# A change to a kernel

A Trainium2 kernel in raw Bass. Each change is traced through the code before it is run; then its result is given, and at the end why.

## The inputs

From the reference program:

~~~python
kernel_name = 'mk_decoder_postln_d1_seqx_r8_c48b53'
~~~

The reference program's inputs, by name, type and shape:

~~~text
x: float32 [64, 64, 256]
ctx_2048: float32 [64, 64, 256]
itok_BxS_0_1023: int32 [64, 64]
L0_attn_Wq: float32 [256, 2048]
L0_attn_Wk: float32 [256, 2048]
L0_attn_Wv: float32 [256, 2048]
L0_attn_Wproj: float32 [2048, 256]
L0_attn_q_rms_w: float32 [128]
L0_attn_k_rms_w: float32 [128]
L0_attn_subln_w: float32 [128]
L0_xattn_W_kvc: float32 [256, 64]
L0_xattn_W_dq: float32 [256, 96]
L0_xattn_W_uq: float32 [96, 2048]
L0_xattn_W_qr: float32 [96, 1024]
L0_xattn_W_uk: float32 [64, 2048]
L0_xattn_W_kr: float32 [64, 64]
L0_xattn_W_uv: float32 [64, 2048]
L0_xattn_W_o: float32 [2048, 256]
L0_ffn_w_gate: float32 [1024, 256]
L0_ffn_w_up: float32 [1024, 256]
L0_ffn_w_down: float32 [256, 1024]
~~~

## The kernel

This version passes the check below. Parts that the changes do not touch are left out, as marked.

~~~python
import concourse.bass as bass
from concourse import mybir
from concourse.alu_op_type import AluOpType as ALU
from contextlib import ExitStack
F32 = mybir.dt.float32
BF16 = mybir.dt.bfloat16
I32 = mybir.dt.int32
ACT = mybir.ActivationFunctionType
AX = mybir.AxisListType.X
P = 128
B, T, C = 64, 64, 256
TOK = B * T
H, D = 16, 128
CC = C // P
TILE = 512
NT = TOK // TILE
PB = TILE // P
HT = TILE // 2
NB = TOK // P
BT = TILE // T
KVC, QC, R = 64, 96, 64
HP = H // 2
DFF = 1024
FC = DFF // P
EPS = 1e-5
SCALE = (D + R) ** -0.5
NEG = -1e30
EXP_LN = "natural_log_exp_and_others"
LOOKBACK = 8
WCOLS = 3 * CC * D + C
MAGIC = 12582912.0
PASSES = ((0, 0), (0, 1), (1, 0))
def wait(eng, sem, count):
    if not isinstance(count, int) or count > 0:
        eng.wait_ge(sem, count)
def high(tile, rows, lo, hi):
    return tile[rows, lo:hi].bitcast(BF16)[:, 1::2]
def high_of(tile, i):
    return tile[:, i, :].bitcast(BF16)[:, 1::2]
def slots(eng, slot, heads, inner=NT, lags=4, peel_last=False):
    last = heads * inner
    for j in range(inner):
        slot(0, j, j, lambda lag: lag <= j)
    looped = heads - 1 if peel_last else heads
    if looped > 1:
        with eng.Fori(1, looped) as h:
            for j in range(inner):
                slot(h, j, h * inner + j, lambda lag: True)
    for n in range(looped * inner, last):
        slot(heads - 1, n - looped * inner, n, lambda lag: True)
    for j in range(lags - 1):
        slot(heads, j, last + j, lambda lag: lag > j)
def at(tile, i):
    return tile[:, i] if isinstance(i, int) else tile[:, bass.ds(i, 1)].squeeze(1)
def build(nc, a, out):
    ctx = ExitStack()
    with ctx:
        def sem(name):
            return ctx.enter_context(nc.semaphore(name))
        def sb(name, shape, dt, where=ctx):
            return where.enter_context(nc.sbuf_tensor(name, shape, dt))
        X = sb("X", [P, NB, C], F32)
        ident = sb("ident", [P, P], F32)
        eps_col = sb("eps_col", [P, 1], F32)
        late = cross_weights(a, sem, sb)
        norm1, norm2 = (Norm(nc, X, eps_col, sem, sb, tag) for tag in ("ln1", "ln2"))
        with ExitStack() as part:
            self_attention(nc, a, X, norm1, ident, eps_col, late, sem, lambda n, s, d: sb(n, s, d, part), part)
        with ExitStack() as part:
            cross_attention(nc, a, X, norm1, norm2, ident, late, sem, lambda n, s, d: sb(n, s, d, part), part)
        with ExitStack() as part:
            feed_forward(nc, a, X, norm2, eps_col, ident, late, out, sem, lambda n, s, d: sb(n, s, d, part), part)
def self_attention(nc, a, X, norm, ident, eps_col, late, sem, sb, part):
    xT = sb("xT", [P, 2, CC, TOK], BF16)
    W = sb("W", [P, 2, 2, WCOLS], BF16)
    x_stage = late["x_stage"]
    w_stage = sb("w_stage", [P, WCOLS], F32)
    bias = sb("bias", [P, H, T], F32)
    qkw = sb("qkw", [P, 4], F32)
    ones = sb("ones", [P, T], BF16)
    eps_qy = sb("eps_qy", [P, 2, 2 * PB], F32)
    q_sq, k_sq, y_sq = sb("q_sq", [P, TILE], F32), sb("k_sq", [P, TILE], F32), sb("y_sq", [P, TILE], F32)
    q_sql, k_sql, y_sql = sb("q_sql", [P, TILE], BF16), sb("k_sql", [P, TILE], BF16), sb("y_sql", [P, TILE], BF16)
    q, ql = sb("q", [P, 2, TILE], F32), sb("ql", [P, 2, TILE], BF16)
    kh, kl = sb("k_hi", [P, 2, TILE], BF16), sb("k_lo", [P, 2, TILE], BF16)
    rk = sb("rk", [P, 2, HT], F32)
    y, yl = sb("y", [P, TILE], F32), sb("yl", [P, TILE], BF16)
    v, vl = sb("v", [P, 4, TILE], F32), sb("vl", [P, 4, TILE], BF16)
    scores, probs = sb("scores", [P, PB, T], F32), sb("probs", [P, PB, T], F32)
    pth, ptl = sb("pth", [P, HT], BF16), sb("ptl", [P, HT], BF16)
    ntop, total = sb("ntop", [P, PB], F32), sb("total", [P, PB], F32)
# ... lines 92 to 100 stand in the diff
    s_q, s_k, s_v, s_s, s_pt, s_y, s_proj = (sem("a_" + n) for n in ("q", "k", "v", "s", "pt", "y", "proj"))
    s_qss, s_kss, s_yss = sem("a_qss"), sem("a_kss"), sem("a_yss")
    s_qsq, s_ksq, s_ysq = sem("a_qsq"), sem("a_ksq"), sem("a_ysq")
    s_qsql, s_ksql, s_ysql = sem("a_qsql"), sem("a_ksql"), sem("a_ysql")
    s_kln, s_rk, s_srk, s_mean, s_rln, s_r = (sem("a_" + n) for n in ("kln", "rk", "srk", "mean", "rln", "r"))
    s_qe, s_ke, s_ve, s_ye, s_pte = (sem("a_" + n) for n in ("qe", "ke", "ve", "ye", "pte"))
# ... lines 107 to 112 stand in the diff
    STEPS = HL * NT
    def weight(parity, z, i, c):
        return W[:, parity, z, (i * CC + c) * D:(i * CC + c + 1) * D]
    def next_head(g, j):
        last = isinstance(g, int) and HL * g + j // NT + 1 == H
        return HL * g + j // NT + 1 if j % NT in W_AT and not last else None
    with nc.Block() as block:
        @block.sync
        def _(sp):
            xsrc = a["xT"].rearrange("(c p) t -> p c t", p=P)
            def load_x(i):
                sp.dma_start(x_stage[:, i % 2], xsrc[:, :, i * TILE:(i + 1) * TILE]).then_inc(s_xld[i % 2], 16)
# ... lines 125 to 130 stand in the diff
                sp.dma_start(qkw[:, k:k + 1], a["L0_attn_" + n].rearrange("(p o) -> p o", o=1)).then_inc(s_const, 16)
            sp.dma_start(ident[:, :], a["ident"]).then_inc(s_const, 16)
            load_x(1)
            sp.dma_start(bias[:, :, :], a["bias"].rearrange("p (h n) -> p h n", h=H)).then_inc(s_biasld, 16)
            sp.wait_ge(s_wlo, 2)
# ... lines 136 to 145 stand in the diff
            for i in range(2):
                sp.wait_ge(s_xlo, NT - 1 + i)
                sp.dma_start(x_stage[:, i % 2], csrc[:, :, i * TILE:(i + 1) * TILE]).then_inc(late["s_ctx"][i % 2], 16)
            with sp.Fori(2, H) as h:
                sp.wait_ge(s_wlo, 2 * h)
                load_w(h)
        @block.tensor
        def _(pe):
            def project(dst, i, parity, tok):
                last = None
                for c in range(CC):
                    for k, (u, z) in enumerate(PASSES):
                        last = nc.tensor.matmul(dst[:, :], weight(parity, u, i, c), xT[:, z, c, tok],
                                                start=(c == 0 and k == 0), stop=(c == CC - 1 and k == 2))
                return last
            def row_square_sums(col, sq, low):
# ... lines 162 to 168 stand in the diff
                tok = slice(t * TILE, (t + 1) * TILE)
                if has(0):
# ... lines 171 to 183 stand in the diff
                                last = nc.tensor.matmul(svP[:, b * D:(b + 1) * D],
                                                        xT[:, u, c, t * TILE + b * P:t * TILE + (b + 1) * P], weight(parity, z, 2, c),
                                                        start=(c == 0 and i == 0), stop=(c == CC - 1 and i == 2))
                    last.then_inc(s_v, 1)
# ... lines 188 to 193 stand in the diff
                    wait(pe, s_ye, n - 2)
                    for m in range(PB // 2):
                        last = nc.tensor.transpose(pyP[:, m * P:(m + 1) * P], probs[:, 2 * m:2 * m + 2, :].rearrange("q i k -> q (i k)"), ident[:, :])
                    last.then_inc(s_pt, 1)
                if has(3):
                    wait(pe, s_yl, n - 2)
                    wait(pe, s_acc, n - 3)
                    for b in range(PB):
                        for i, (u, z) in enumerate(PASSES):
                            y_part = high(y, slice(None), b * P, (b + 1) * P) if u == 0 else yl[:, b * P:(b + 1) * P]
                            last = nc.tensor.matmul(projP[:, b * C:(b + 1) * C], y_part, W[:, (j - 3) // NT % 2, z, 3 * CC * D:],
                                                    start=(i == 0), stop=(i == 2))
                    last.then_inc(s_proj, 1)
# ... lines 207 to 219 stand in the diff
                    s = (j - 1) % 2
                    wait(pe, s_ql, n)
                    wait(pe, s_kl, n)
                    wait(pe, s_ve, n + 1 if has(0) else n)
                    wait(pe, s_bias, n - 1)
                    q_parts, k_parts = (high_of(q, s), ql[:, s, :]), (kh[:, s, :], kl[:, s, :])
                    for i in range(PB):
                        for k, (u, z) in enumerate(PASSES):
                            for p in range(2):
                                own = slice(p * HT + i * T, p * HT + (i + 1) * T)
                                last = nc.tensor.matmul(svP[p * T:(p + 1) * T, i * T:(i + 1) * T], q_parts[u][:, own], k_parts[z][:, own],
                                                        start=(k == 0), stop=(k == 2))
                    last.then_inc(s_s, 1)
                if has(2):
                    s = (j - 2) % 4
                    wait(pe, s_ptl, n - 1)
                    wait(pe, s_vl, n - 1)
                    p_parts = (pth, ptl)
                    for m in range(PB // 2):
                        for p in range(2):
                            d = slice((2 * p + m) * D, (2 * p + m + 1) * D)
                            col = slice(m * P + p * T, m * P + (p + 1) * T)
                            for k, (u, z) in enumerate(PASSES):
                                for half in range(2):
                                    rows = slice(half * T, (half + 1) * T)
                                    v_part = high(v[:, s, :], rows, d.start, d.stop) if u == 0 else vl[rows, s, d]
                                    last = nc.tensor.matmul(pyP[:, half * TILE + col.start:half * TILE + col.stop], v_part, p_parts[z][rows, col],
                                                            start=(k == 0), stop=(k == 2))
                    last.then_inc(s_y, 1)
            pe.wait_ge(s_init, 1)
            pe.wait_ge(s_const, 4 * 16)
            slots(pe, slot, H // HL, STEPS, peel_last=True)
        @block.scalar
        def _(act):
            def high_x(i):
                act.wait_ge(s_xld[i % 2], 16 * (i // 2 + 1))
                nc.scalar.activation(xT[:, 0, :, i * TILE:(i + 1) * TILE], x_stage[:, i % 2], ACT.Copy).then_inc(s_xhi, 1)
            def high_w(h, parity, part_):
                cols = slice(part_ * WP, (part_ + 1) * WP)
                if part_ == 0:
                    wait(act, s_wsc, h + 1)
                nc.scalar.activation(W[:, parity, 0, cols], w_stage[:, cols], ACT.Copy).then_inc(s_whi, 1)
            def slot(g, j, n, has):
                if has(3):
                    wait(act, s_y, n - 2)
                    wait(act, s_yss, n - 3)
                    by_pair = pyP[:, :].rearrange("d (e x) -> d e x", e=2)[:, :, 0:HT].rearrange("d e (m n) -> d m e n", m=PB // 2)
                    nc.scalar.activation(y_sq[:, :].rearrange("d (m e n) -> d m e n", m=PB // 2, e=2), by_pair, ACT.Square).then_inc(s_ysq, 1)
                    wait(act, s_proj, n - 3)
                    nc.scalar.activation(y[:, :].rearrange("d (m e n) -> d m e n", m=PB // 2, e=2), by_pair, ACT.Copy).then_inc(s_ye, 1)
# ... lines 270 to 276 stand in the diff
                if has(2):
                    wait(act, s_top, n - 1)
                    wait(act, s_pt, n - 2)
                    wait(act, s_eps, n - 2)
                    for b in range(PB):
                        last = nc.scalar.activation(probs[:, b, :], scores[:, b, :], ACT.Exp, bias=ntop[:, b:b + 1], accum_out=total[:, b:b + 1])
                    last.then_inc(s_exp, 1)
                if has(0):
                    wait(act, s_k, n + 1)
# ... lines 286 to 292 stand in the diff
                    wait(act, s_bias, n - 1 if has(2) else n - 2)
                    wait(act, s_acc, n - 3)
                    nc.scalar.activation(r[:, cols], mean_sq[:, cols], ACT.Ln).then_inc(s_rln, 1)
                    wait(act, s_rln, n)
                    nc.scalar.activation(r[:, cols], r[:, cols], ACT.Exp, scale=-0.5).then_inc(s_r, 1)
                if has(2):
                    wait(act, s_pt, n - 1)
                    wait(act, s_y, n - 2)
                    nc.scalar.activation(pth[:, :], pyP[:, 0:HT], ACT.Copy).then_inc(s_pte, 1)
                if has(0):
                    wait(act, s_s, n - 1)
# ... lines 304 to 310 stand in the diff
                    if h is not None:
                        wait(act, s_proj, NT * (h - 1))
                        high_w(h, (j // NT + 1) % 2, W_AT.index(j % NT))
            nc.scalar.preload_act_table_set(EXP_LN)
            act.wait_ge(s_init, 1)
            high_x(0)
            high_w(0, 0, 0)
            high_w(0, 0, 1)
            act.wait_ge(s_qkw, 1)
            slots(act, slot, H // HL, STEPS, peel_last=True)
        @block.vector
        def _(dve):
            def low_x(i):
                dve.wait_ge(s_xhi, i + 1)
                nc.vector.tensor_tensor(xT[:, 1, :, i * TILE:(i + 1) * TILE], x_stage[:, i % 2], xT[:, 0, :, i * TILE:(i + 1) * TILE],
                                        ALU.subtract).then_inc(s_xlo, 1)
            def scale_w(h):
                wait(dve, s_wld, 16 * (h + 1))
                wp = w_stage[:, 3 * CC * D:]
                nc.vector.tensor_scalar(wp, wp, qkw[:, 2:3], None, ALU.mult).then_inc(s_wsc, 1)
            def mask_of(i):
                m = late["mask"][:, i * BT:(i + 1) * BT, :]
                dve.wait_ge(late["s_square"], 2 * i + 2)
                nc.vector.tensor_scalar(m, m, (LOOKBACK / 2) ** 2, NEG, ALU.is_gt, ALU.mult)
            def slot(g, j, n, has):
                if has(2):
                    row = at(bias, HL * g + (j - 2) // NT)
                    if isinstance(n, int) and n == 2:
                        dve.wait_ge(s_biasld, 16)
                    wait(dve, s_s, n - 1)
                    wait(dve, s_rk, n - 1)
                    nc.vector.tensor_tensor(svP[:, 0:HT], svP[:, 0:HT], rk[:, j % 2, :], ALU.mult).then_inc(s_srk, 1)
                    wait(dve, s_srk, n - 1)
                    wait(dve, s_r, n - 1)
                    wait(dve, s_exp, n - 2)
                    for b in range(PB):
                        last = nc.vector.scalar_tensor_tensor(scores[:, b, :], svP[:, b * T:(b + 1) * T], r[:, b:b + 1], row, ALU.mult, ALU.add)
                    last.then_inc(s_bias, 1)
                    wait(dve, s_bias, n - 1)
# ... lines 350 to 357 stand in the diff
                    for b in range(PB):
                        acc = X[:, jj * PB + b, :]
                        last = nc.vector.scalar_tensor_tensor(acc, projP[:, b * C:(b + 1) * C], r[:, PB + b:PB + b + 1], acc, ALU.mult, ALU.add)
                    last.then_inc(s_acc, 1)
                    if isinstance(n, int) and n - 4 >= (H - 1) * NT:
                        wait(dve, s_acc, n - 3)
                        for b in range(PB):
                            norm.statistics(jj * PB + b)
                if has(2):
                    wait(dve, s_exp, n - 1)
                    wait(dve, s_mean, n - 1)
                    nc.vector.scalar_tensor_tensor(eps_qy[:, j % 2, PB:2 * PB], total[:, :], EPS, total[:, :], ALU.mult, ALU.mult).then_inc(s_eps, 1)
                if has(0):
                    wait(dve, s_v, n + 1)
                    wait(dve, s_y, n - 3)
                    nc.vector.tensor_copy(v[:, j % 4, :], svP[:, :]).then_inc(s_ve, 1)
                if has(1) or has(3):
# ... lines 375 to 385 stand in the diff
                        low_x(j + 1)
                if has(2):
                    wait(dve, s_pte, n - 1)
                    wait(dve, s_y, n - 2)
                    nc.vector.tensor_tensor(ptl[:, :], pyP[:, 0:HT], pth[:, :], ALU.subtract).then_inc(s_ptl, 1)
                if has(0):
                    s = j % 2
                    wait(dve, s_ke, n + 1)
                    wait(dve, s_s, n - 1)
                    nc.vector.scalar_tensor_tensor(kl[:, s, :], kP[:, :], qkw[:, 3:4], kh[:, s, :], ALU.mult, ALU.subtract).then_inc(s_kl, 1)
                    h = next_head(g, j)
                    if h is not None and j % NT == W_AT[0]:
                        scale_w(h)
                if has(0) and isinstance(n, int) and n == j:
                    if j == MASK_AT - 1:
                        dve.wait_ge(late["s_seg"], 3 * 16)
                        nc.vector.tensor_copy(late["segf"][:, :], late["seg"][:, :]).then_inc(late["s_segf"], 1)
                    if MASK_AT < j <= MASK_AT + NT:
                        mask_of(j - MASK_AT - 1)
            nc.vector.memset(ones[:, :], 1.0)
            nc.vector.memset(eps_qy[:, :, :], EPS)
            nc.vector.memset(eps_col[:, :], EPS).then_inc(s_init, 1)
            low_x(0)
            dve.wait_ge(s_const, 4 * 16)
            nc.vector.scalar_tensor_tensor(qkw[:, 3:4], qkw[:, 0:1], D ** -0.5, qkw[:, 1:2],
                                           ALU.mult, ALU.mult).then_inc(s_qkw, 1)
            scale_w(0)
            dve.wait_ge(s_qkw, 1)
            slots(dve, slot, H // HL, STEPS, lags=5, peel_last=True)
        @block.gpsimd
        def _(pool):
            def low_part(dst, src):
                return nc.gpsimd.tensor_tensor(dst[:, :], src[:, :], high(src, slice(None), 0, TILE), ALU.subtract)
            def low_w(h, parity, part_):
                cols = slice(part_ * WP, (part_ + 1) * WP)
                wait(pool, s_whi, 2 * h + part_ + 1)
                nc.gpsimd.tensor_tensor(W[:, parity, 1, cols], w_stage[:, cols], W[:, parity, 0, cols], ALU.subtract).then_inc(s_wlo, 1)
            def square_of_tile(i):
                segf, keys, s_square = late["segf"], late["keys"], late["s_square"]
                m = late["mask"][:, i * BT:(i + 1) * BT, :]
                pool.wait_ge(late["s_segf"], 1)
                nc.gpsimd.tensor_tensor(m, segf[:, i * BT:(i + 1) * BT].unsqueeze(2).to_broadcast([P, BT, T]),
                                        keys[:, :].unsqueeze(1).to_broadcast([P, BT, T]), ALU.subtract).then_inc(s_square, 1)
                pool.wait_ge(s_square, 2 * i + 1)
                nc.gpsimd.tensor_tensor(m, m, m, ALU.mult).then_inc(s_square, 1)
            def slot(g, j, n, has):
                if has(3):
                    wait(pool, s_ysq, n - 2)
                    wait(pool, s_yss, n - 3)
                    low_part(y_sql, y_sq).then_inc(s_ysql, 1)
                    wait(pool, s_ye, n - 2)
                    wait(pool, s_proj, n - 3)
                    low_part(yl, y).then_inc(s_yl, 1)
                if has(0):
                    wait(pool, s_qsq, n + 1)
                    wait(pool, s_qss, n)
                    low_part(q_sql, q_sq).then_inc(s_qsql, 1)
                    wait(pool, s_ksq, n + 1)
                    wait(pool, s_kss, n)
                    low_part(k_sql, k_sq).then_inc(s_ksql, 1)
                    wait(pool, s_qe, n + 1)
                    wait(pool, s_s, n - 1)
                    nc.gpsimd.tensor_tensor(ql[:, j % 2, :], q[:, j % 2, :], high_of(q, j % 2), ALU.subtract).then_inc(s_ql, 1)
                    wait(pool, s_ve, n + 1)
                    wait(pool, s_y, n - 3)
                    nc.gpsimd.tensor_tensor(vl[:, j % 4, :], v[:, j % 4, :], high_of(v, j % 4), ALU.subtract).then_inc(s_vl, 1)
                    h = next_head(g, j)
                    if h is not None:
                        low_w(h, (j // NT + 1) % 2, W_AT.index(j % NT))
                    if isinstance(n, int) and n == j and MASK_AT <= j < MASK_AT + NT:
                        square_of_tile(j - MASK_AT)
            low_w(0, 0, 0)
            low_w(0, 0, 1)
            slots(pool, slot, H // HL, STEPS, peel_last=True)
class Norm:
    def __init__(self, nc, X, eps_col, sem, sb, tag):
        self.nc, self.X, self.eps_col = nc, X, eps_col
        self.stats = sb(tag + "_stats", [P, NB, 6], F32)
        self.mean, self.var = sb(tag + "_mean", [P, NB], F32), sb(tag + "_var", [P, NB], F32)
        self.gap, self.rstd, self.shift = (sb(f"{tag}_{n}", [P, NB], F32) for n in ("gap", "rstd", "shift"))
        self.s_stats, self.s_small, self.s_ln, self.s_rstd, self.s_shift = (sem(f"{tag}_{n}") for n in ("stats", "small", "ln", "rstd", "shift"))
    def statistics(self, block):
        return self.nc.vector.bn_stats(at(self.stats, block), at(self.X, block)).then_inc(self.s_stats, 1)
# ... lines 469 to 479 left out
    def roots(self, act):
        act.wait_ge(self.s_small, 6)
        self.nc.scalar.activation(self.rstd[:, :], self.var[:, :], ACT.Ln, bias=self.eps_col[:, :]).then_inc(self.s_ln, 1)
        act.wait_ge(self.s_ln, 1)
        self.nc.scalar.activation(self.rstd[:, :], self.rstd[:, :], ACT.Exp, scale=-0.5).then_inc(self.s_rstd, 1)
# ... lines 485 to 487 left out
    def by_vector(self, block):
        x = self.X[:, block, :]
        return self.nc.vector.tensor_scalar(x, x, self.mean[:, block:block + 1], self.rstd[:, block:block + 1], ALU.subtract, ALU.mult)
    def by_scalar(self, block):
        x = self.X[:, block, :]
        return self.nc.scalar.activation(x, x, ACT.Identity, bias=self.shift[:, block:block + 1], scale=self.rstd[:, block:block + 1])
def cross_weights(a, sem, sb):
    x_stage = sb("x_stage", [P, 2, CC, TILE], F32)
    okv = sb("okv", [P, H * (C + 2 * KVC)], F32)
    wo = okv[:, 0:H * C].rearrange("p (h n) -> p h n", h=H)
    ukT = okv[:, H * C:H * (C + KVC)].rearrange("p (h n) -> p h n", h=H)
    uvT = okv[:, H * (C + KVC):].rearrange("p (h n) -> p h n", h=H)
    uqT = sb("uqT", [P, H, QC], F32)
    qr, qrs = sb("qr", [QC, H * R], F32), sb("qrs", [QC, H * R], F32)
# ... lines 502 to 516 left out
def prepare_cross(nc, a, norm, ident, late, sem, own, qc, kh, KV, WQ, WB):
    X = norm.X
# ... lines 519 to 522 left out
    def ps(name, n=TILE):
        return own.enter_context(nc.psum_tensor(name, [P, n], F32))
# ... lines 525 to 530 left out
    kvP, tkP, krP, qcP = ps("kvP"), ps("tkP"), ps("krP"), ps("qcP")
    xtP = ps("xtP", CC * TILE)
    foldP = [ps("fold0"), ps("fold1")]
# ... lines 534 to 553 left out
    with nc.Block() as block:
        @block.sync
        def _(sp):
            src = a["ctxT"].rearrange("(c p) t -> p c t", p=P)
            for i in range(2, NT):
                sp.wait_ge(s_clo, i - 1)
                sp.dma_start(stage[:, i % 2], src[:, :, i * TILE:(i + 1) * TILE]).then_inc(s_ctx[i % 2], 16)
        @block.tensor
        def _(pe):
            pe.wait_ge(s_ld, late["weights"])
            for k in range(SLOTS):
# ... lines 565 to 578 left out
                if 0 <= m < NT:
                    pe.wait_ge(s_norm, m + 1)
                    wait(pe, s_xlo, m)
                    for c in range(CC):
                        for b in range(PB):
                            last = nc.tensor.transpose(xtP[:, c * TILE + b * P:c * TILE + (b + 1) * P],
                                                       X[:, m * PB + b, c * P:(c + 1) * P], ident[:, :])
# ... lines 586 to 614 left out
        def _(act):
            act.wait_ge(s_ld, late["weights"])
            norm.roots(act)
            for k in range(SLOTS):
                t, e, m = k - 1, k - 2, k - LAG_X
                if k < NT:
                    act.wait_ge(s_ctx[k % 2], 16 * (k // 2 + 1))
                    wait(act, s_tk, k - 1)
                    nc.scalar.activation(ctxT[:, k % 2, 0], stage[:, k % 2], ACT.Copy).then_inc(s_chi, 1)
                for i in plain_of_slot.get(k, ()):
                    src, dst = plain[i]
                    nc.scalar.activation(dst(0), src, ACT.Copy).then_inc(s_phi, 1)
                if 0 <= e < NT:
                    act.wait_ge(s_turn, e + 1)
                    wait(act, s_rope, e)
                    nc.scalar.activation(turned_lo[:, :], turned[R:P, :], ACT.Copy).then_inc(s_turn_lo, 1)
                if 0 <= m - 1 < NT:
                    act.wait_ge(s_qc, m)
                    nc.scalar.activation(qc[0:QC, 0, (m - 1) * TILE:m * TILE], qcP[0:QC, :], ACT.Copy).then_inc(s_qhi, 1)
                if 0 <= e < NT:
                    act.wait_ge(s_rope, e + 1)
                    nc.scalar.activation(kh[:, 0, e * TILE:(e + 1) * TILE], kf[:, e % 2, :], ACT.Copy).then_inc(s_khi, 1)
                if 0 <= m < NT:
                    act.wait_ge(s_xt, m + 1)
                    wait(act, s_qc, m - 1)
                    nc.scalar.activation(x1T[:, m % 2, 0], xtP[:, :].rearrange("p (c t) -> p c t", c=CC), ACT.Copy).then_inc(s_xhi, 1)
                if 0 <= t < NT:
                    act.wait_ge(s_kv, t + 1)
                    wait(act, s_klo, t - 1)
                    nc.scalar.activation(kf[0:KVC, t % 2, :], kvP[0:KVC, :], ACT.Copy).then_inc(s_kf, 1)
                    act.wait_ge(s_tk, t + 1)
                    tk = tkP[:, 0:PB * KVC].rearrange("p (b k) -> p b k", b=PB)
                    nc.scalar.activation(KV[0:T, t * PB:(t + 1) * PB, 0:KVC], tk[0:T], ACT.Copy)
                    nc.scalar.activation(KV[T:P, t * PB:(t + 1) * PB, KVC:P], tk[T:P], ACT.Copy).then_inc(s_KV, 1)
                if k < len(folds):
                    act.wait_ge(s_fold, k + 1)
                    nc.scalar.activation(fold_dst(k, 0), fold_src(k), ACT.Copy).then_inc(s_fhi, 1)
        @block.vector
        def _(dve):
            norm.moments(dve)
            dve.wait_ge(norm.s_rstd, 1)
            for k in range(SLOTS):
# ... lines 657 to 670 left out
                if 0 <= m - 1 < NT:
                    tok = slice((m - 1) * TILE, m * TILE)
                    dve.wait_ge(s_qhi, m)
                    nc.vector.tensor_tensor(qc[0:QC, 1, tok], qcP[0:QC, :], qc[0:QC, 0, tok], ALU.subtract).then_inc(s_qlo, 1)
# ... lines 675 to 707 left out
def cross_attention(nc, a, X, norm, next_norm, ident, late, sem, sb, part):
# ... lines 709 to 725 left out
    def ps(name, n=TILE):
        return part.enter_context(nc.psum_tensor(name, [P, n], F32))
    qP = [ps("xq0"), ps("xq1"), ps("xq2")]
    sP, ptP, oP = ps("xsP"), ps("xptP"), ps("xoP")
    projP = ps("xprojP", PB * C)
    s_q, s_s, s_pt, s_o, s_proj = (sem("c_" + n) for n in ("q", "s", "pt", "o", "proj"))
    s_lat, s_rot, s_qh, s_ql, s_bias, s_top, s_exp, s_inv, s_norm = (sem("c_" + n) for n in ("lat", "rot", "qh", "ql", "bias", "top", "exp", "inv", "norm"))
    s_pte, s_oe, s_ol, s_acc = (sem("c_" + n) for n in ("pte", "oe", "ol", "acc"))
    with nc.Block() as block:
        @block.sync
        def _(sp):
            for k, name in enumerate(("wgT", "wuT", "wdT")):
                cols = CC * DFF
                src = a[name].rearrange("(c p) n -> p c n", p=P)
                dst = late["okv"][:, k * cols:(k + 1) * cols].rearrange("p (c n) -> p c n", n=src.shape[2])
                sp.dma_start(dst, src).then_inc(late["s_ffn"], 16)
        @block.tensor
        def _(pe):
            def slot(g, j, n, has):
                if has(2):
# ... lines 746 to 749 left out
                    for b in range(BT):
                        key = slice(jj * TILE + b * T, jj * TILE + (b + 1) * T)
# ... lines 752 to 755 left out
                if has(0):
                    wait(pe, s_lat, n)
                    wait(pe, s_rot, n)
                    for k in range(3):
                        for i, (u, z) in enumerate(PASSES):
                            last = nc.tensor.matmul(qP[k][:, :], at(WQ[:, u, :, k], g), qc[:, z, j * TILE:(j + 1) * TILE],
                                                    start=(i == 0), stop=(i == 2))
                        last.then_inc(s_q, 1)
# ... lines 764 to 776 left out
                if has(5):
# ... lines 778 to 780 left out
                    for b in range(PB):
                        for i, (u, z) in enumerate(PASSES):
                            o_part = high(oT, slice(None), b * P, (b + 1) * P) if u == 0 else oTl[:, b * P:(b + 1) * P]
# ... lines 784 to 787 left out
        def _(act):
            def slot(g, j, n, has):
                if has(5):
# ... lines 791 to 794 left out
                    for i in range(2):
                        for par in range(2):
                            last = nc.scalar.activation(dst[i * KVC:(i + 1) * KVC, :, par, :], src[par * KVC:(par + 1) * KVC, :, i, :], ACT.Copy)
                    last.then_inc(s_oe, 1)
                if has(0):
                    wait(act, s_q, 3 * n + 1)
                    wait(act, s_s, n - 1)
                    for i in range(2):
                        last = nc.scalar.activation(qh[0:KVC, j % 2, :, i, :], qP[0][i * KVC:(i + 1) * KVC, :].rearrange("p (b t) -> p b t", b=BT),
                                                    ACT.Copy, scale=SCALE)
                    last.then_inc(s_lat, 1)
                if has(2):
# ... lines 807 to 810 left out
                    for b in range(BT):
                        last = nc.scalar.activation(probs[:, s, b, :], scores[:, b, :], ACT.Exp, bias=ntop[:, b:b + 1], accum_out=total[:, b:b + 1])
                    last.then_inc(s_exp, 1)
                if has(3):
                    wait(act, s_pt, n - 2)
                    wait(act, s_o, n - 3)
                    nc.scalar.activation(probsT[:, :], ptP[:, :], ACT.Copy).then_inc(s_pte, 1)
                k = j - 3
                if isinstance(n, int) and n >= HP * NT and 0 <= k < 3:
                    wait(act, late["s_ffn"], 3 * 16)
                    wait(act, s_q, 3 * HP * NT)
                    wait(act, late["s_abs"], k)
                    cols = CC * DFF
                    nc.scalar.activation(qc[:, 0, 0:cols], late["okv"][:, k * cols:(k + 1) * cols], ACT.Abs,
# ... lines 825 to 828 left out
        def _(dve):
            def slot(g, j, n, has):
# ... lines 831 to 834 left out
                if has(6):
                    acc = X[:, ((j - 6) % NT) * PB:((j - 6) % NT + 1) * PB, :]
# ... lines 837 to 839 left out
                    if isinstance(n, int) and n >= HP * NT:
# ... lines 841 to 851 left out
                if has(0):
                    wait(dve, s_qh, n)
                    for k in range(2):
                        wait(dve, s_q, 3 * n + 2 + k)
                        last = nc.vector.tensor_tensor(turn[:, k], qP[1 + k][:, :].rearrange("p (b t) -> p b t", b=BT),
# ... lines 857 to 860 left out
                    for i in range(2):
                        rows = slice(i * R, (i + 1) * R)
# ... lines 863 to 866 left out
        def _(pool):
            def slot(g, j, n, has):
# ... lines 869 to 872 left out
                if has(5):
                    wait(pool, s_oe, n - 4)
                    wait(pool, s_proj, n - 5)
                    nc.gpsimd.tensor_tensor(oTl[:, :], oT[:, :], high(oT, slice(None), 0, TILE), ALU.subtract).then_inc(s_ol, 1)
# ... lines 877 to 884 left out
def feed_forward(nc, a, X, norm, eps_col, ident, late, out, sem, sb, part):
    last_norm = Norm(nc, X, eps_col, sem, sb, "ln3")
# ... lines 887 to 892 left out
    with ExitStack() as own:
# ... lines 894 to 898 left out
        ones = tmp("onesf", [P, P])
# ... lines 900 to 903 left out
        s_ones, s_sum, s_wsc, s_winv, s_wm, s_wr, s_wdone = (sem("q_" + n) for n in ("ones", "sum", "wsc", "winv", "wm", "wr", "wdone"))
        s_norm, s_max, s_sc, s_inv, s_xs, s_t, s_te = (sem("q_" + n) for n in ("norm", "max", "sc", "inv", "xs", "t", "te"))
        WEIGHTS_AT = 0
        with nc.Block() as block:
            @block.scalar
            def _(act):
# ... lines 910 to 912 left out
                for m in range(NT + 1):
                    if m < NT:
                        act.wait_ge(s_inv, m + 1)
                        wait(act, s_t, m - 1)
                        for b in range(PB):
                            n = m * PB + b
                            last = nc.scalar.activation(xs[:, m % 2, b, :], X[:, n, :], ACT.Identity, bias=magic[:, :], scale=xinv[:, n:n + 1])
                        last.then_inc(s_xs, 1)
                    if m >= 1:
                        act.wait_ge(s_t, m)
                        nc.scalar.activation(xqT[:, :, (m - 1) * TILE:m * TILE], tP[(m - 1) % 2][:, :].rearrange("p (c t) -> p c t", c=CC),
                                             ACT.Copy, bias=-MAGIC).then_inc(s_te, 1)
                    k = m - WEIGHTS_AT
                    if 0 <= k < 3:
                        act.wait_ge(s_winv, 1)
                        nc.scalar.activation(wf[k], wf[k], ACT.Identity, bias=magic[:, :], scale=winv[:, k:k + 1]).then_inc(s_wm, 1)
            @block.vector
            def _(dve):
                nc.vector.memset(ones[:, :], 1.0)
# ... lines 932 to 934 left out
                for m in range(NT):
                    blocks = slice(m * PB, (m + 1) * PB)
# ... lines 937 to 940 left out
                    nc.vector.tensor_reduce(xsc[:, blocks], X[:, blocks, :], AX, ALU.max, apply_absolute_value=True).then_inc(s_max, 1)
                    dve.wait_ge(s_max, m + 1)
                    nc.vector.tensor_scalar(xsc[:, blocks], xsc[:, blocks], EPS, 1.0 / 127.0, ALU.max, ALU.mult).then_inc(s_sc, 1)
                    dve.wait_ge(s_sc, m + 1)
                    nc.vector.reciprocal(xinv[:, blocks], xsc[:, blocks]).then_inc(s_inv, 1)
# ... lines 946 to 959 left out
            def _(pe):
                pe.wait_ge(s_ones, 1)
                nc.tensor.matmul(sumP[:, 0:3], ones[:, :], late["w_sums"][:, :], start=True, stop=True).then_inc(s_sum, 1)
# ... lines 963 to 983 left out
    def column(tile, n):
        return tile[:, n:n + 1] if isinstance(n, int) else tile[:, bass.ds(n, 1)]
    with nc.Block() as block:
        @block.tensor
        def _(pe):
            def slot(g, j, n, has):
                if has(0):
                    for w, dst, free, ready in ((wg, gP, s_sig, s_g), (wu, uP, s_h, s_u)):
                        wait(pe, free, n)
                        for f in range(DFF // TILE):
                            for c in range(CC):
                                x = xqT[:, c, n * P:(n + 1) * P] if isinstance(n, int) else xqT[:, c, bass.ds(n * P, P)]
# ... lines 996 to 1012 left out
        def _(act):
            def slot(g, j, n, has):
                if has(0):
                    wait(act, s_g, n + 1)
                    wait(act, s_h, n - 1)
                    nc.scalar.activation(sig[:, j % 2, :], gP[:, :], ACT.Sigmoid, scale=column(gsc, n)).then_inc(s_sig, 1)
                if has(1):
# ... lines 1020 to 1022 left out
                    nc.scalar.activation(hm[:, s, :], hs[:, s, :], ACT.Identity, bias=magic[:, :], scale=hinv[:, jj:jj + 1]).then_inc(s_hm, 1)
                if has(2):
                    wait(act, s_t, n - 1)
                    wait(act, s_dn, n - 3)
                    nc.scalar.activation(hqT[:, j % 2, :], tP[:, :], ACT.Copy, bias=-MAGIC).then_inc(s_te, 1)
# ... lines 1028 to 1036 left out
        def _(sp):
            dst = out.rearrange("(n p) c -> p n c", p=P)
            for m in range(NT):
                blocks = slice(m * PB, (m + 1) * PB)
                sp.wait_ge(s_ndve, m + 1)
                sp.wait_ge(s_nact, m + 1)
                sp.dma_start(dst[:, blocks, :], X[:, blocks, :]).then_inc(s_out, 16)
            sp.wait_ge(s_out, 16 * NT)
        @block.vector
        def _(dve):
            def slot(g, j, n, has):
# ... lines 1048 to 1060 left out
                if has(3):
# ... lines 1062 to 1064 left out
                    x = at(X, n - 3)
# ... lines 1066 to 1075 left out
def constants():
    import numpy as np
    dist = (np.arange(P)[:, None] % T) - np.arange(T)[None, :]
    slopes = np.array([2.0 ** (-8.0 * (h + 1) / H) for h in range(H)])
    bias = np.where(dist[:, None, :] >= 0, -dist[:, None, :] * slopes[None, :, None], NEG).reshape(P, H * T)
# ... lines 1081 to 1086 left out
    return {"ident": np.eye(P, dtype=np.float32), "bias": bias.astype(np.float32),
            "rope": rope.astype(np.float32), "keys": keys.astype(np.float32)}
def kernel(**inputs):
# ... lines 1090 to 1098 left out
    heads = [np.asarray(inputs["L0_attn_" + n]).reshape(CC, P, H, D).transpose(2, 1, 0, 3).reshape(H, P, CC * D) for n in ("Wq", "Wk", "Wv")]
    arrays["wqkvp"] = np.concatenate(heads + [np.asarray(inputs["L0_attn_Wproj"]).reshape(H, D, C)], axis=2).reshape(H * P, WCOLS)
# ... lines 1101 to 1105 left out
    arrays["qrs"] = W_qr.reshape(QC, H, R)[:, :, swap].reshape(QC, H * R)
# ... lines 1107 to 1117 left out
~~~

## The check

Each version is built for the chip and then run in the instruction-level simulator with its race detector on. The run must end, and the outputs must be finite and agree with the reference within bounds. A version can fail by a data race, a semaphore race, a deadlock, NaN or inf, wrong values, a read of memory that it has not written, or a refusal by the build. The simulator fills memory that was never written with NaN and refuses most reads of bytes that still belong to an earlier tile.

## Change 1, to the kernel above

~~~diff
--- before.py
+++ after.py
@@ -92,9 +92,10 @@
     mean_sq, r = sb("mean_sq", [P, 2 * PB], F32), sb("r", [P, 2 * PB], F32)
     def ps(name, n=TILE):
         return part.enter_context(nc.psum_tensor(name, [P, n], F32))
-    qkssP, kP, svP, qyssP = ps("qkssP"), ps("kP"), ps("svP"), ps("qyssP")
+    qP, kP, svP, ssP = ps("qP"), ps("kP"), ps("svP"), ps("ssP")
     pyP, projP = ps("pyP", 2 * TILE), ps("projP", PB * C)
-    s_const, s_init, s_qkw, s_biasld, s_xtok = (sem("a_" + n) for n in ("const", "init", "qkw", "biasld", "xtok"))
+    s_const, s_init, s_qkw, s_biasld = (sem("a_" + n) for n in ("const", "init", "qkw", "biasld"))
+    s_xtok = [sem("a_xtok0"), sem("a_xtok1")]
     s_xld = [sem("a_xld0"), sem("a_xld1")]
     s_xhi, s_xlo = sem("a_xhi"), sem("a_xlo")
     s_wld, s_wsc, s_whi, s_wlo = sem("a_wld"), sem("a_wsc"), sem("a_whi"), sem("a_wlo")
@@ -107,6 +108,7 @@
     s_ql, s_kl, s_vl, s_yl, s_ptl = (sem("a_" + n) for n in ("ql", "kl", "vl", "yl", "ptl"))
     s_bias, s_top, s_exp, s_eps, s_acc = (sem("a_" + n) for n in ("bias", "top", "exp", "eps", "acc"))
     MASK_AT = NT - 1
+    KS = TILE // 2
     W_AT = (4, 5)
     WP = WCOLS // len(W_AT)
     HL = 8
@@ -125,6 +127,9 @@
             def load_w(h):
                 sp.dma_start(w_stage[:, :], a["wqkvp"][h * P:(h + 1) * P, :] if isinstance(h, int)
                              else a["wqkvp"][bass.ds(h * P, P), :]).then_inc(s_wld, 16)
+            def load_tokens(i):
+                blocks = slice(i * PB, (i + 1) * PB)
+                sp.dma_start(X[:, blocks, :], a["x"].rearrange("(n p) c -> p n c", p=P)[:, blocks, :]).then_inc(s_xtok[i % 2], 16)
             load_x(0)
             load_w(0)
             for k, n in enumerate(("q_rms_w", "k_rms_w", "subln_w")):
@@ -136,10 +141,12 @@
             load_w(1)
             sp.wait_ge(s_xlo, 1)
             load_x(2)
-            sp.dma_start(X[:, :, :], a["x"].rearrange("(n p) c -> p n c", p=P)).then_inc(s_xtok, 16)
             for i in range(3, NT):
+                load_tokens(i - 3)
                 sp.wait_ge(s_xlo, i - 1)
                 load_x(i)
+            for i in range(NT - 3, NT):
+                load_tokens(i)
             for dst, src, signal in late["loads"]:
                 sp.dma_start(dst, src).then_inc(signal, 16)
             csrc = a["ctxT"].rearrange("(c p) t -> p c t", p=P)
@@ -162,7 +169,7 @@
                 last = None
                 for b in range(PB):
                     for i, part_ in enumerate((high(sq, slice(None), b * P, (b + 1) * P), low[:, b * P:(b + 1) * P])):
-                        last = nc.tensor.matmul(qyssP[:, col + b:col + b + 1], part_, ones[:, 0:1], start=(i == 0), stop=(i == 1))
+                        last = nc.tensor.matmul(ssP[:, col + b:col + b + 1], part_, ones[:, 0:1], start=(i == 0), stop=(i == 1))
                 return last
             def slot(g, j, n, has):
                 t, parity = j % NT, j // NT % 2
@@ -171,13 +178,14 @@
                     if isinstance(n, int) and n == t:
                         wait(pe, s_xlo, t + 1)
                     if t == 0:
-                        wait(pe, s_wlo, 2 * (HL * g + j // NT + 1))
+                        wait(pe, s_wlo, 2 * (HL * g + j // NT) + 1)
                     wait(pe, s_qe, n)
-                    wait(pe, s_kln, n)
-                    project(qkssP, 0, parity, tok).then_inc(s_q, 1)
+                    project(qP, 0, parity, tok).then_inc(s_q, 1)
                     wait(pe, s_kl, n)
                     project(kP, 1, parity, tok).then_inc(s_k, 1)
                     wait(pe, s_bias, n - 1)
+                    if t == 0:
+                        wait(pe, s_wlo, 2 * (HL * g + j // NT + 1))
                     for b in range(PB):
                         for c in range(CC):
                             for i, (u, z) in enumerate(PASSES):
@@ -188,6 +196,7 @@
                 if has(3):
                     wait(pe, s_ysql, n - 2)
                     wait(pe, s_mean, n - 1)
+                    wait(pe, s_kln, n if has(0) else H * NT)
                     row_square_sums(PB, y_sq, y_sql).then_inc(s_yss, 1)
                 if has(2):
                     wait(pe, s_exp, n - 1)
@@ -207,13 +216,13 @@
                 if has(0):
                     wait(pe, s_qsql, n + 1)
                     wait(pe, s_mean, n)
+                    wait(pe, s_kln, n)
                     row_square_sums(0, q_sq, q_sql).then_inc(s_qss, 1)
                     wait(pe, s_ksql, n + 1)
-                    wait(pe, s_qe, n + 1)
                     for z in range(2):
                         for p in range(2):
                             cols = slice(p * HT, (p + 1) * HT)
-                            last = nc.tensor.matmul(qkssP[p * T:(p + 1) * T, 0:HT], ones[:, :], k_sql[:, cols] if z else high(k_sq, slice(None), cols.start, cols.stop),
+                            last = nc.tensor.matmul(ssP[p * T:(p + 1) * T, KS:KS + HT], ones[:, :], k_sql[:, cols] if z else high(k_sq, slice(None), cols.start, cols.stop),
                                                     start=(z == 0), stop=(z == 1))
                     last.then_inc(s_kss, 1)
                 if has(1):
@@ -270,7 +279,7 @@
                 if has(0):
                     wait(act, s_q, n + 1)
                     wait(act, s_qss, n)
-                    by_half = qkssP[:, :].rearrange("d (p i t) -> d p i t", p=2, i=PB)
+                    by_half = qP[:, :].rearrange("d (p i t) -> d p i t", p=2, i=PB)
                     nc.scalar.activation(q_sq[:, :].rearrange("d (i p t) -> d p i t", p=2, i=PB), by_half, ACT.Square).then_inc(s_qsq, 1)
                     if isinstance(n, int) and n == j and j + 1 < NT:
                         high_x(j + 1)
@@ -286,7 +295,7 @@
                     wait(act, s_kss, n)
                     nc.scalar.activation(k_sq[:, :], kP[:, :], ACT.Square).then_inc(s_ksq, 1)
                     wait(act, s_s, n - 1)
-                    nc.scalar.activation(q[:, j % 2, :], qkssP[:, :], ACT.Copy).then_inc(s_qe, 1)
+                    nc.scalar.activation(q[:, j % 2, :], qP[:, :], ACT.Copy).then_inc(s_qe, 1)
                 if has(1) or has(3):
                     cols = slice(0 if has(1) else PB, 2 * PB if has(3) else PB)
                     wait(act, s_mean, n)
@@ -304,7 +313,7 @@
                     nc.scalar.activation(kh[:, j % 2, :], kP[:, :], ACT.Copy, scale=qkw[:, 3:4]).then_inc(s_ke, 1)
                     wait(act, s_kss, n + 1)
                     wait(act, s_srk, n - 1)
-                    nc.scalar.activation(rk[:, j % 2, :], qkssP[:, 0:HT], ACT.Ln, bias=eps_col[:, :], scale=1.0 / D).then_inc(s_kln, 1)
+                    nc.scalar.activation(rk[:, j % 2, :], ssP[:, KS:KS + HT], ACT.Ln, bias=eps_col[:, :], scale=1.0 / D).then_inc(s_kln, 1)
                     wait(act, s_kln, n + 1)
                     nc.scalar.activation(rk[:, j % 2, :], rk[:, j % 2, :], ACT.Exp, scale=-0.5).then_inc(s_rk, 1)
                     h = next_head(g, j)
@@ -350,8 +359,8 @@
                     nc.vector.tensor_reduce(ntop[:, :], scores[:, :, :], AX, ALU.max, negate=True).then_inc(s_top, 1)
                 if has(4):
                     jj = (j - 4) % NT
-                    if isinstance(n, int) and n == 4:
-                        dve.wait_ge(s_xtok, 16)
+                    if isinstance(n, int) and 4 <= n < 4 + NT:
+                        dve.wait_ge(s_xtok[n % 2], 16 * ((n - 4) // 2 + 1))
                     wait(dve, s_proj, n - 3)
                     wait(dve, s_r, n - 1)
                     wait(dve, s_acc, n - 4)
@@ -375,11 +384,12 @@
                     cols = slice(0 if has(1) else PB, 2 * PB if has(3) else PB)
                     if has(1):
                         wait(dve, s_qss, n)
+                        wait(dve, s_kln, n)
                     if has(3):
                         wait(dve, s_yss, n - 2)
                         wait(dve, s_eps, n - 2)
                     wait(dve, s_rln, n - 1)
-                    nc.vector.scalar_tensor_tensor(mean_sq[:, cols], qyssP[:, cols], 1.0 / D, eps_qy[:, (j - 3) % 2, cols],
+                    nc.vector.scalar_tensor_tensor(mean_sq[:, cols], ssP[:, cols], 1.0 / D, eps_qy[:, (j - 3) % 2, cols],
                                                    ALU.mult, ALU.add).then_inc(s_mean, 1)
                 if has(0) and isinstance(n, int) and n == j:
                     if j + 1 < NT:
~~~

### Trace

1. The hunks, in order.
 - PSUM names: `qkssP` becomes `qP`, and `qyssP` becomes `ssP`. `s_xtok` becomes two semaphores.
 - `KS = 256` is new.
 - SP: `load_tokens(i)` loads four blocks of `X` on `s_xtok[i % 2]`. Five calls are interleaved with `load_x(3..7)` and three follow; the single whole-`X` load goes.
 - PE: row sums of q and y go to `ssP`. The q/k projection waits for `s_wlo` 2h+1, the v projection for 2h+2. The `s_kln` wait before the q projection and the `s_qe, n + 1` wait before the k sums go. `s_kln` waits are added before the y sums and q sums. The k sums move to `ssP[..., 256:512]`.
 - ACT: q reads come from `qP`, the Ln reads from `ssP`.
 - DVE: waits on `s_xtok[n % 2]` for n = 4..11. The mean gains `wait(dve, s_kln, n)` and reads `ssP`.

2. Sizes. TILE=512, NT=8, PB=4, HT=256. Banks: `qP`, `kP`, `svP`, `ssP` take 4, `pyP` 2, `projP` (1024 fp32) 2, so 8 as before. In `ssP`, q takes columns 0..3, y 4..7 and k 256..511, all disjoint and inside 512. With H//HL = 2 and `peel_last`, `looped` is 1, so no Fori runs: n is an int from 0 to 127, then the tail.

3. Does `qP` lose protection with the removed `s_kln` wait? Its readers are now the Square (`s_qsq`) and the Copy (`s_qe`). The next projection waits `wait(pe, s_qe, n)`, and the previous item's q sums waited `s_qsql`, which Pool raises after `s_qsq`. Both reads precede the write. The removed `s_qe, n + 1` guarded the k sums overwriting q in one bank; they no longer share it.

4. Can ACT's Ln and PE collide in `ssP`? At slot n PE's y sums wait `s_kln` n, meaning the Ln of item n-1 has finished. The q sums wait the same. The k sums follow the q sums on PE, and ACT's Ln of item n waits `s_kss` n+1. In slot 5: y sums need kln 5, the Ln of item 4. The PE writes before Ln(5) are y, q, k of slot 5, all complete in order at `s_kss` 6. Ordered.

5. Can DVE's mean collide with PE or ACT? The mean of slot n raises `s_mean` to n. For n=1 it waits qss 1 and kln 1; the latter follows kss 1, so PE's k sums are over. PE's next q sums wait `s_mean` 1. At n=5 the mean waits yss 3, issued by PE in slot 5 after the k sums of slot 4; the q sums of slot 5 wait `s_mean` 5. Ln of item 5 follows those q sums. So the mean is between y sums and q sums, with ACT idle on that bank by `wait(dve, s_kln, n)`.

6. Tail. At n=128 `has(0)` is false, and the y sums wait `s_kln` H*NT = 128, which is reached. At n=129 and 130 the mean has no `has(1)`, but its yss wait follows that PE wait. Ordered.

7. Do the start flags damage anything in the shared bank? The Trainium skill's PSUM page says a start clears bits over the whole bank in its quadrants, never data. Each row sum is an adjacent start/stop pair. The k groups alternate p, in rows 0..63 and 64..127, which are different quadrants. No other `ssP` group opens between them, so no partial sum is lost.

8. Do the added waits form a cycle? DVE slot n waits kln n. Ln of item n-1 sits in ACT slot n-1 and needs `s_kss` n (PE slot n-1) and srk n-2 (DVE slot n-1, earlier). For n≥2 the DVE slot already waits `s_exp` n-1, raised in ACT slot n after that Ln. For n=1 only slot-0 work is needed. Previously PE waited kln n even earlier in the slot. No cycle.

9. Weights. WCOLS = 768+256 = 1024 and WP = 512. Part 0 is columns 0..511, exactly Wq (0..255) and Wk (256..511). `low_w` raises `s_wlo` to 2h+1 after part 0, and it waits on the high part. Wv and Wproj lie in part 1; the v projection waits 2h+2. Disjoint columns make the early start safe.

10. Token loads. SP order: load_x(2), tokens 0, wait xlo 2, load_x(3), tokens 1, wait xlo 3, load_x(4), tokens 2, wait xlo 4, and so on to tokens 4, load_x(7), tokens 5, 6, 7. Tokens 0, 2, 4, 6 share `s_xtok[0]`; tokens 1, 3, 5, 7 share `s_xtok[1]`. DVE waits 16 at n=4, 16 at n=5, 32 at n=6, up to 64 at n=10 and n=11. Parity and totals match.

11. Does anything make tokens 0 land before tokens 2 is issued? Between them SP waits only `s_xlo` 2 and 3. `low_x` raises these from `x_stage` data and `s_xhi`, with no term in `s_xtok`. `s_xlo` 3 comes in DVE slot 1, whereas the first `s_xtok` wait is in slot 4. So tokens 2 can be issued while tokens 0 is still in flight, before any wait has observed 16.

12. Then `dve.wait_ge(s_xtok[0], 16)` at n=4 can be met by part of tokens 0 plus part of tokens 2. The skill's DMA page says exactly this: each engine posts its own increment, completion is not FIFO per issuing engine, and two DMAs in flight on one semaphore let a wait pass early. The same holds for tokens 1 and 3 at n=5, and for 32 at n=6.

13. Contrast with `s_xld`: `load_x(i)` is issued after `s_xlo` i-1, which follows consumption of load i-2, so each of those semaphores has one load in flight. `s_const` has four loads, but its waits ask for the full 64. The token loads copy the parity without the wait that makes parity sufficient.

14. Weighing. The `ssP` sharing, riskiest on its face, is closed by the `s_kln` and `s_mean` waits. The remaining fault is the intermediate wait on `s_xtok[k]` with unordered increments. It exists on the program's ordering whatever the timing, so the race check should object to it as a semaphore race; the stale read of `X` is its consequence. The forecast is a failure of that kind, with some chance that same-queue loads are treated as ordered.

Verdict before the run: it fails with a semaphore race (chance of passing: 12 in 100).

### Result

The version passed the check.

## Why change 1 passed

A near version failed with a data race:

~~~text
PsumBankConflict: PSUM bank conflict (core 0): DVE READ(ssP) and the earlier Activation READ(ssP) both use PSUM bank 3, partitions 0-31, and nothing orders them: the earlier instruction is Activation instruction #9 and engine DVE is only synchronized with Activation instructions through #8.
Prior Instruction I-17834 : ACT Activation wait:S[a_kss]>=1 out=[dt.float32@rk_set:[[512, 128], [1, 256]]] in=[dt.float32@ssP_set+256:[[512, 128], [1, 256]], dt.float32@eps_col_set:[[1, 128], [1, 1]], 0.0078125, 0] func=ActivationFunctionType.Ln  update:S[a_kln]++1
[cut]
~~~

From that version to this one:

~~~diff
--- before.py
+++ after.py
@@ -385,4 +385,5 @@
                     if has(1):
                         wait(dve, s_qss, n)
+                        wait(dve, s_kln, n)
                     if has(3):
                         wait(dve, s_yss, n - 2)
~~~

The tightest place is bank `ssP`. Before the change the k sums and their Ln used `qkssP`, while the mean read `qyssP`, so separate banks kept ACT and DVE apart. Now ACT's Ln reads `ssP[:, KS:KS + HT]` and DVE's mean reads `ssP[:, cols]`. The columns are disjoint, but the PSUM page of the Trainium skill says two engines on one bank and quadrant collide, reads against reads included.

`wait(dve, s_kln, n)` orders them. It bears the load at n = 1: `s_qss` 1 comes before the k sums and the Ln of item 0, and the waits on `s_rln` and `s_exp` are not yet active. From n = 2, DVE's earlier `wait(dve, s_exp, n - 1)` already covers the Ln of item n-1. The near version lacks just that line, and its message names this pair: the Activation waiting `S[a_kss]>=1` and updating `a_kln`, against a DVE read of `ssP`, bank 3.

On the other side, PE's sums wait for `s_mean` and `s_kln`, and the next Ln waits `s_kss` n+1, behind PE's q sums.

The weights hold too: part 0 is exactly the Wq and Wk columns.

The trace in hindsight. Step 14 went wrong as a forecast. It assumed that the checker would reject `dve.wait_ge(s_xtok[n % 2], 16 * ((n - 4) // 2 + 1))` because two token loads may share a semaphore in flight. The run accepted it. No message shows the checker's rule.

The DMA page still says that such a wait can pass early, and step 11 is right that the printed lines put no completion wait between `load_tokens(0)` and `load_tokens(2)`. Step 12 missed that, by the same page, an increment lands only after every earlier write from its engine. `load_x(3)` is issued behind `load_tokens(0)` and is consumed by `low_x(3)` in DVE slot 2, so if both loads use all 16 engines, tokens 0 has landed before n = 4; `load_x(4)` and `load_x(5)` do the same for tokens 1 and 2 before n = 5 and n = 6. Tokens 5, 6 and 7 have no `load_x` behind them, but SP issues `late["loads"]` right after them and DVE waits for 48 on `late["s_seg"]` in slot 6, so if those loads use all 16 engines too, these tokens have landed before n = 9; on a chip it is not run. Before the run, the two-way split by parity showed a deliberate allowance but not a sufficient order, so step 14's own doubt deserved more weight than 12 expresses.

Steps 4 to 8 are sound. Step 5 found the line that matters, and step 8 noted that from n = 2 it is implied, without drawing out that n = 1 alone needs it.

To carry over. When two PSUM tensors are merged into one bank, check every pair of engines on it, reads against reads too, and run the first trips by hand, where waits with a lag are not yet active. Keep a DMA-semaphore hazard taken from a skill page apart from what the checker enforces.
